# A change to a kernel

A Trainium2 kernel in raw Bass. Each change is traced through the code before it is run; then its result is given, and at the end why.

## The inputs

From the reference program:

~~~python
kernel_name = 'mk_adaln_ffn_d1_seqx_r8_a362b8'
~~~

The reference program's inputs, by name, type and shape:

~~~text
x: float32 [128, 32, 256]
itok_B_0_7: int32 [128]
fside_8xS_0: float32 [8, 32]
L0_cond_weights: float32 [8, 32, 32]
L0_ffn_gate_w: float32 [64, 256]
L0_ffn_w1: float32 [64, 176, 256]
L0_ffn_w2: float32 [64, 256, 176]
L0_ffn_w3: float32 [64, 176, 256]
L0_ffn_sw1: float32 [352, 256]
L0_ffn_sw2: float32 [256, 352]
L0_ffn_sw3: float32 [352, 256]
~~~

## The kernel

This version passes the check below. Parts that the changes do not touch are left out, as marked.

~~~python
import numpy as np
import concourse.bass as bass
from concourse import mybir
from contextlib import ExitStack
F32, I32, BF16, F16 = mybir.dt.float32, mybir.dt.int32, mybir.dt.bfloat16, mybir.dt.float16
F32R = mybir.dt.float32r
ACT, ALU, AX = mybir.ActivationFunctionType, mybir.AluOpType, mybir.AxisListType
B, C, T = 128, 32, 256
NSUB = 8
D = T
E, TOPK, INTER, CAP = 64, 6, 176, 128
SINTER = 2 * INTER
P = 128
N = B * C
NT = N // P
SPT = P // C
KD = D // P
GT = 4
NG = NT // GT
GTOK = GT * P
ROW = D + E
IH = INTER // 2
SCH = [(0, 128), (128, 128), (256, SINTER - 256)]
UNITS = 2 * len(SCH)
HTOK = GTOK // 2
EARLY = 2
NB = NG // 2
LOOPED = 3
SPG = GTOK // C
SLOTS = 4
XS = 8
LB = 16
WROW = P + 1
WRING = 3
BIG = 3.0e38
GONE = -3.0e38
FLOOR = -87.3
UNCHOSEN = 64 * 128
HALF_N = N // 2
HALF_CAP = CAP / 2 - 0.5
TO_CAP = 1.5 * 2 ** 23 * CAP
def wait(eng, sem, count):
    if not (isinstance(count, int) and count <= 0):
        eng.wait_ge(sem, count)
def wait_apart(eng, sem, count, passed):
    if not (isinstance(count, int) and count <= 0):
        eng.wait_ge(sem, count)
        eng.sem_inc(passed, 1)
def slot_of(b):
    return (b + EARLY) % 2
def build_adaln_moe(nc, x, subj, table, gate_t, w13_t, w2_t, sw13_t, sw2_t, out):
    x_rows = x.rearrange("b c t -> (b c) t").rearrange("(i p) t -> p i t", p=P)
    out_rows = out.rearrange("b c t -> (b c) t").rearrange("(i p) t -> p i t", p=P)
    ctx = ExitStack()
    with ctx:
        def sb(name, shape, dt):
            return ctx.enter_context(nc.sbuf_tensor(name, shape, dt))
        def sem(name):
            return ctx.enter_context(nc.semaphore(name))
        rows_dram = nc.dram_tensor("rows_dram", (N, ROW), F32).ap()
        acc_dram = [nc.dram_tensor(f"acc{a}_dram", (N + CAP, D), F32).ap() for a in range(2)]
# ... lines 62 to 67 left out
        sw13lo = sb("sw13lo", [P, KD, 2 * SINTER], F32R)
        sw2hi = sb("sw2hi", [P, len(SCH), D], F32R)
        sw2lo = sb("sw2lo", [P, len(SCH), D], F32R)
        gate_sb = sb("gate_sb", [P, KD, E], F32)
        subj_sb = sb("subj_sb", [P, NT], I32)
# ... lines 73 to 80 left out
        def carve(start, *shape):
            size = int(np.prod(shape))
            names = "abc"[:len(shape)]
            v = front[:, start:start + size].rearrange(
                f"p ({' '.join(names)}) -> p {' '.join(names)}", **dict(zip(names, shape)))
            return v, start + size
        ey, at = carve(0, SLOTS, D)
        ehT, at = carve(at, 2, 2, P)
# ... lines 89 to 119 left out
        def staging(i, a):
            n = GT * D
            if i < 3:
                v = back[:, (2 * i + a) * 2 * n:(2 * i + a + 1) * 2 * n].bitcast(F32)
            elif i < 5:
                v = front[:, (2 * (i - 3) + a) * n:(2 * (i - 3) + a + 1) * n]
            else:
                v = y_all[:, (2 * (i - 5) + a) * GT:(2 * (i - 5) + a + 1) * GT, :, :].rearrange("p q k c -> p (q k c)")
            return v.rearrange("p (q n) -> p q n", q=GT)
# ... lines 129 to 155 left out
        bank = [ctx.enter_context(nc.psum_tensor(f"bank{i}", [P, 512], F32)) for i in range(8)]
# ... lines 157 to 169 left out
        for name in (
# ... lines 171 to 177 left out
            "onepos_done", "oneexp_done", "payload_done", "tab_done", "tab_final", "idxf_done", "empty_done", "idx_done",
            "unit_done", "silu_done", "z_done", "zadd_done",
            "sums_started", "ri_done", "wi_done", "xt_done", "xhi_done", "xlo_done", "whi_done", "wlo_done", "h_done", "eg_done", "eh_done",
            "eht_done", "ehT_done", "ey_done", "eyrow_done",
            "hTlo_done", "half_summed", "out_stored",
        ):
            s[name] = sem(name)
        x_in = [sem(f"x_in{i}") for i in range(2)]
        wblk_in = [sem(f"wblk_in{i}") for i in range(WRING)]
        y_stored = [sem(f"y_stored{i}") for i in range(2)]
        w13_in = [sem(f"w13_in{i}") for i in range(SLOTS)]
        w2_in = [sem(f"w2_in{i}") for i in range(SLOTS)]
        xe_in = [sem(f"xe_in{i}") for i in range(XS)]
        acc_added = [sem(f"acc_added{i}") for i in range(2)]
        acc_in = [sem(f"acc_in{g}") for g in range(NG)]
        block = ctx.enter_context(nc.Block())
        def over_bodies(eng, body):
            for b in range(NB):
                body(b)
        def landed(e, slot):
            if isinstance(e, int):
                return ((e - SLOTS) // 2 + 1) * 16 if e >= SLOTS else 0
            return e * 8 - (SLOTS + slot % 2) * 8 + 16
        LATE = list(range(EARLY, NG))
        TAIL = list(range(EARLY + LOOPED, NG))
        SUMS = [0, 2, 1, *range(3, NG)]
        def piece(j):
            return j // 2 if j % 2 == 0 else None
        def piece_before(j):
            return j // 2 if j % 2 == 1 else None
        @block.sync
        def _(sp):
            for j in range(SPT):
                sp.dma_start(subj_sb[j * C:(j + 1) * C, :], subj[j:j + 1, :].to_broadcast([C, NT])).then_inc(s["subj_in"], 16)
            def load_group(g):
                sp.dma_start(x_all[:, g * GT:(g + 1) * GT, :], x_rows[:, g * GT:(g + 1) * GT, :]).then_inc(x_in[g % 2], 16)
            def store_scores(b):
                sp.wait_ge(s["score_done"], b + 1)
                sp.dma_start(rows_tiles[:, 2 * b * GT:2 * (b + 1) * GT, D:ROW],
                             scores.rearrange("p a q e -> p (a q) e")).then_inc(s["p_stored"], 16)
            def start_sum(g):
                sp.wait_ge(s["zadd_done"], g * 2 + 2)
                sp.dma_start(acc_tiles[0][:, g * GT:(g + 1) * GT, :], x_all[:, g * GT:(g + 1) * GT, :]).then_inc(s["sums_started"], 16)
            load_group(0)
            load_group(1)
            sp.dma_start(gate_sb[:, :, :], gate_t).then_inc(s["gate_in"], 16)
            sp.dma_start(sw13[:, :, :], sw13_t).then_inc(s["sw_in"], 16)
            sp.dma_start(sw2[:, 0:2, :], sw2_t[0:2 * P, :].rearrange("(m p) n -> p m n", p=P)).then_inc(s["sw_in"], 16)
            sp.dma_start(sw2[0:SCH[2][1], 2, :], sw2_t[2 * P:SINTER, :]).then_inc(s["sw_in"], 16)
            sp.wait_ge(s["pool_const"], 1)
            for a in range(2):
                sp.dma_start(acc_dram[a][N:N + CAP, :], zeros[:, :]).then_inc(s["sums_started"], 16)
            for g in range(NG):
                if g + 2 < NG:
                    sp.wait_ge(x_in[g % 2], (g // 2 + 1) * 16)
                    load_group(g + 2)
                for a in range(2):
                    if a == 1 or g in LATE:
                        sp.dma_start(acc_tiles[a][:, g * GT:(g + 1) * GT, :],
                                     zeros[:, :].unsqueeze(1).to_broadcast([P, GT, D])).then_inc(s["sums_started"], 16)
                sp.wait_ge(s["yrow_done"], g * GT + GT)
                sp.dma_start(rows_tiles[:, g * GT:(g + 1) * GT, 0:D], yrow[:, g % 2, :, :]).then_inc(y_stored[g % 2], 16)
                if g % 2 == 1 and g > 1:
                    store_scores(g // 2 - 1)
                    if g > 3:
                        start_sum(g // 2 - 2)
            store_scores(NB - 1)
            def load_w13(e, slot):
                wait(sp, s["wlo_done"], (e - SLOTS + 1) * KD)
                sp.dma_start(w13[:, slot, :, :], w13_t[bass.ds(e, 1)].rearrange("a p k n -> p (a k) n")).then_inc(w13_in[slot], 16)
            def load_w2(e, slot):
                wait(sp, s["ey_done"], e - SLOTS + 1)
                sp.dma_start(w2[:, slot, :, :], w2_t[bass.ds(e, 1)].rearrange("a p k n -> p (a k) n")).then_inc(w2_in[slot], 16)
            for slot in range(SLOTS):
                load_w13(slot, slot)
                load_w2(slot, slot)
            for g in range(2, EARLY):
                start_sum(g)
            for slot in range(2):
                load_w13(SLOTS + slot, slot)
            with sp.Fori(1, E // SLOTS - 1) as it:
                for slot in range(SLOTS):
                    load_w2(it * SLOTS + slot, slot)
                    load_w13(it * SLOTS + (slot + 2), (slot + 2) % SLOTS)
            for e in range(E - SLOTS, E):
                load_w2(e, e % SLOTS)
                if e + 2 < E:
                    load_w13(e + 2, (e + 2) % SLOTS)
            def load_sum(g, a):
                sp.dma_start(acc_sb[a][g], acc_tiles[a][:, g * GT:(g + 1) * GT, :]).then_inc(acc_in[g], 16)
            def store_result(g):
                sp.wait_ge(s["sum_done"], SUMS.index(g) + 1)
                sp.dma_start(out_rows[:, g * GT:(g + 1) * GT, :], x_all[:, g * GT:(g + 1) * GT, :]).then_inc(s["out_stored"], 16)
            sp.wait_ge(acc_added[0], E // 2 * 16)
            load_sum(0, 0)
            load_sum(2, 0)
            sp.wait_ge(acc_added[1], E // 2 * 16)
            load_sum(0, 1)
            load_sum(2, 1)
# ... lines 277 to 279 left out
            for g in range(3, NG):
                for a in range(2):
                    load_sum(g, a)
                store_result(SUMS[g - 2])
            store_result(NG - 2)
            store_result(NG - 1)
            sp.wait_ge(s["out_stored"], NG * 16)
        @block.gpsimd
        def _(pool):
            nc.gpsimd.iota(iota_p[:, :], [[1, 1]], base=0, channel_multiplier=1,
                           allow_small_or_imprecise_dtypes=True).then_inc(s["iota_done"], 1)
            nc.gpsimd.memset(ident[:, :], 1.0)
            nc.gpsimd.memset(earlier[:, :], 1.0)
# ... lines 293 to 300 left out
            def gather_weights(g):
                if g == 0:
                    pool.wait_ge(s["sel_row_done"], 1)
                wait(pool, s["yrow_done"], (g - WRING + 1) * GT)
                for q in range(GT):
                    pool.indirect_dma_start(wblk[:, g % WRING, q, :], None, table,
                                            bass.IndirectOffsetOnAxis(sel_row[:, g * GT + q:g * GT + q + 1], 0),
                                            bounds_check=SPT * NSUB * C - 1, oob_is_err=False).then_inc(wblk_in[g % WRING], 16)
            gather_weights(0)
            gather_weights(1)
# ... lines 311 to 321 left out
            nc.gpsimd.iota(iota_c[:, :, :], [[1, P], [0, TOPK]], base=0, channel_multiplier=0,
                           allow_small_or_imprecise_dtypes=True).then_inc(s["one_hot_const"], 1)
            def left_of_h(g, u):
                m = SCH[u // 2][1]
                where = (slice(0, m), u // 2, slice((u % 2) * HTOK, (u % 2 + 1) * HTOK))
                pool.wait_ge(s["hThi_done"], g * UNITS + u + 1)
                nc.gpsimd.tensor_tensor(hTlo[where], hf[0:m, u % 2, :], hThi[where].bitcast(F32),
                                        ALU.subtract).then_inc(s["hTlo_done"], 1)
            def carry_of(g):
                pool.wait_ge(s["chosen_done"], g + 1)
                wait(pool, s["carry_done"], g)
                nc.gpsimd.tensor_tensor(pair[:, :, :], chosen[:, g * GT:g * GT + 2, :], chosen[:, g * GT + 2:g * GT + 4, :],
                                        ALU.add).then_inc(s["pair_done"], 1)
                pool.wait_ge(s["pair_done"], g + 1)
                nc.gpsimd.tensor_tensor(gsum[:, :], pair[:, 0, :], pair[:, 1, :], ALU.add).then_inc(s["gsum_done"], 1)
                pool.wait_ge(s["gsum_done"], g + 1)
                nc.gpsimd.tensor_tensor(carry[:, g + 1, :], carry[:, g, :],
                                        gsum[:, :], ALU.add).then_inc(s["carry_done"], 1)
            def scores_of(b):
                pool.wait_ge(s["recip_done"], b + 1)
                wait(pool, s["p_stored"], b * 16)
                nc.gpsimd.tensor_tensor(scores[:, :, :, :], exps[:, :, :, :],
                                        rsum[:, :, :].unsqueeze(3).to_broadcast([P, 2, GT, E]),
                                        ALU.mult).then_inc(s["score_done"], 1)
            def left_of_y(g, slot):
                for k in range(KD):
                    pool.wait_ge(s["yhi_done"], g * KD + k + 1)
                    where = (slice(None), k, slice(slot * GTOK, (slot + 1) * GTOK))
                    last = nc.gpsimd.tensor_tensor(ylo[where].rearrange("p (q c) -> p q c", q=GT), y_all[:, g * GT:(g + 1) * GT, k, :],
                                                   yhi[where].bitcast(F32).rearrange("p (q c) -> p q c", q=GT), ALU.subtract)
                    last.then_inc(s["ylo_done"], 1)
# ... lines 353 to 380 left out
            pool.wait_ge(s["idx_done"], 1)
            def gather(e, slot, rounds):
                if rounds is not None:
                    pool.wait_ge(s["xt_done"], e - XS + 1)
                    pool.wait_ge(s["eh_done"], e - XS + 1)
                wait_apart(pool, s["ri_done"], e + 1, s["pool_passed"])
                pool.indirect_dma_start(xe[:, slot, :], None, rows_dram, bass.IndirectOffsetOnAxis(ri[:, slot, 0:1], 0),
                                        bounds_check=N - 1, oob_is_err=False).then_inc(xe_in[slot], 16)
            def scatter(e, slot):
                a = slot % 2
                wait(pool, acc_added[a], (e - a) // 2 * 16 if isinstance(e, int) else e * 8 - a * 8)
                wait_apart(pool, s["wi_done"], e + 1, s["pool_passed"])
                wait_apart(pool, s["eyrow_done"], e + 1, s["pool_passed"])
                pool.indirect_dma_start(acc_dram[a], bass.IndirectOffsetOnAxis(wi[:, slot, 0:1], 0), ey[:, slot, :], None,
                                        bounds_check=N + CAP - 1, oob_is_err=True, compute_op=ALU.add).then_inc(acc_added[a], 16)
            for slot in range(XS):
                gather(slot, slot, None)
# ... lines 398 to 409 left out
        def _(act):
            def load_table(function, before):
                wait(act, s["warm_done"], before)
                nc.scalar.activation(warm[:, :], zeros[:, 0:1], function).then_inc(s["warm_done"], 1)
            act.wait_ge(s["pool_const"], 1)
            load_table(ACT.Exp, 0)
            def round_shared_weights():
                act.wait_ge(s["sw_in"], 48)
                nc.scalar.copy(sw13hi[:, :, :], sw13[:, :, :])
                nc.scalar.copy(sw2hi[:, 0:2, :], sw2[:, 0:2, :])
                nc.scalar.copy(sw2hi[0:SCH[2][1], 2, :], sw2[0:SCH[2][1], 2, :]).then_inc(s["swhi_done"], 1)
            def take_rows(g, par, rounds):
                wait(act, y_stored[par], rounds * 16)
                for q in range(GT):
                    act.wait_ge(s["y_done"], g * 2 + q // 2 + 1)
                    nc.scalar.activation(yrow[:, par, q, :], y_ps[q // 2][:, q % 2, :], ACT.Identity,
                                         bias=wblk[:, g % WRING, q, P:WROW]).then_inc(s["yrow_done"], 1)
            def take_yT(g):
                for h in range(2):
                    act.wait_ge(s["yT_done"], g * 2 + h + 1)
                    nc.scalar.copy(y_all[:, bass.ds(g * GT + 2 * h, 2), :, :], yT_ps[h]).then_inc(s["ytr_done"], 1)
            def round_half_y(g, slot, k):
                act.wait_ge(s["ytr_done"], g * 2 + 2)
                nc.scalar.copy(yhi[:, k, bass.ds(slot * GTOK, GTOK)].rearrange("p (q c) -> p q c", q=GT),
                               y_all[:, bass.ds(g * GT, GT), k, :]).then_inc(s["yhi_done"], 1)
            def round_y(g, slot):
                wait(act, s["unit_done"], g * UNITS - UNITS)
                for k in range(KD):
                    round_half_y(g, slot, k)
            def exp_of(b):
                load_table(ACT.Exp, b * 2 + 1)
                act.wait_ge(s["key_done"], b * 2 + 2)
                wait(act, s["score_done"], b)
                nc.scalar.activation(exps[:, :, :, :], key[:, :, :, 0:E], ACT.Exp).then_inc(s["exp_done"], 1)
                load_table(ACT.Silu, b * 2 + 2)
            def silu(g, u):
                m = SCH[u // 2][1]
                act.wait_ge(s["unit_done"], g * UNITS + u + 1)
                wait(act, s["hf_done"], g * UNITS + u - 1)
                nc.scalar.activation(sg[0:m, u % 2, :], unit_ps[u % 2][0:m, 0, :], ACT.Silu).then_inc(s["silu_done"], 1)
            def round_h(g, u):
                m = SCH[u // 2][1]
                act.wait_ge(s["hf_done"], g * UNITS + u + 1)
                wait(act, s["z_done"], g * 2)
                nc.scalar.copy(hThi[0:m, u // 2, (u % 2) * HTOK:(u % 2 + 1) * HTOK], hf[0:m, u % 2, :]).then_inc(s["hThi_done"], 1)
            def pay(r, par, tables=None):
                if isinstance(r, int) and r == 0:
                    act.wait_ge(s["ids_done"], 1)
                act.wait_ge(s["oneexp_done"], r + 1)
                wait(act, s["tab_done"], r - 1 if tables is None else tables)
                for q in range(GT):
                    last = nc.scalar.activation(payload[:, par, q, :, :], oneexp[:, par, q, :, :], ACT.Copy,
                                                scale=ids[:, bass.ds(r * GT + q, 1)])
                last.then_inc(s["payload_done"], 1)
            def body(b):
# ... lines 465 to 472 left out
                take_yT(b * 2)
                if b < EARLY:
                    round_y(b, slot_of(b))
                if behind:
# ... lines 477 to 492 left out
                if b > 0:
                    pay(b * 2 - 2, 0)
                if b == EARLY:
                    round_y(EARLY, slot_of(EARLY))
                exp_of(b)
            over_bodies(act, body)
            def round_w(e, slot, rounds):
                act.wait_ge(w13_in[slot], (rounds + 1) * 16)
                wait(act, s["h_done"], e - 1)
                nc.scalar.copy(w13hi[slot % 2], w13[:, slot, :, :]).then_inc(s["whi_done"], 1)
            for r in range(NG - 3, NG):
                pay(r, r % 2)
            act.wait_ge(s["unit_done"], EARLY * UNITS)
            for e in range(2):
                round_w(e, e, 0)
            def take_xT(e, slot):
                act.wait_ge(s["xt_done"], e + 1)
                wait(act, s["h_done"], e - 1)
                nc.scalar.copy(xeThi[slot % 2], xeT_ps).then_inc(s["xhi_done"], 1)
            def take_h(e, slot):
                act.wait_ge(s["h_done"], e + 1)
                wait(act, s["eh_done"], e - 1)
                nc.scalar.activation(eg[:, slot % 2, :], h_ps[:, 0:INTER], ACT.Silu).then_inc(s["eg_done"], 1)
            def take_y(e, slot):
                act.wait_ge(s["ey_done"], e + 1)
                wait(act, acc_added[slot % 2], landed(e, slot))
                nc.scalar.copy(ey[:, slot, :], ey_ps).then_inc(s["eyrow_done"], 1)
            def steady(e, slot, rounds, silu_of=None, round_of=None, y_of=None):
                take_xT(e + 1, slot + 1)
                round_w(e + 1, (slot + 1) % SLOTS, rounds)
                take_h(e, slot)
                if silu_of is not None:
                    silu(*silu_of)
                if round_of is not None:
                    round_h(*round_of)
                if y_of is not None:
                    g, k = y_of
                    act.wait_ge(s["unit_done"], g * UNITS)
                    round_half_y(g, 0, k)
                take_y(e - 1, (slot - 1) % SLOTS)
            take_xT(0, 0)
            take_xT(1, 1)
            take_h(0, 0)
            for e in range(1, XS):
                steady(e, e % SLOTS, (e + 1) // SLOTS)
            with act.Fori(0, LOOPED) as it:
                for j in range(LB):
                    u, v = piece(j), piece_before(j)
                    steady(it * LB + (XS + j), j % SLOTS, it * (LB // SLOTS) + (XS + j + 1) // SLOTS,
                           (it + EARLY, u) if u is not None and u < UNITS else None,
                           (it + EARLY, v) if v is not None and v < UNITS else None,
                           (it + (EARLY + 1), j - 2 * UNITS) if 0 <= j - 2 * UNITS < KD else None)
            for e in range(E - XS, E - 1):
                steady(e, e % SLOTS, (e + 1) // SLOTS)
            take_h(E - 1, (E - 1) % SLOTS)
            take_y(E - 2, (E - 2) % SLOTS)
            take_y(E - 1, (E - 1) % SLOTS)
            def round_tail(i):
                for k in range(KD):
                    act.wait_ge(s["h_done"], E)
                    wait(act, s["unit_done"], (TAIL[i] - 1) * UNITS if i > 1 else 0)
                    round_half_y(TAIL[i], i % 2, k)
            if len(TAIL) > 1:
                round_tail(1)
            for i, g in enumerate(TAIL):
                silu(g, 0)
                for u in range(1, UNITS):
                    silu(g, u)
                    round_h(g, u - 1)
                if i + 2 < len(TAIL):
                    round_tail(i + 2)
                round_h(g, UNITS - 1)
        @block.vector
        def _(dve):
            for j in range(SPT):
                last = nc.vector.memset(block_row[j * C:(j + 1) * C, :], float(j * (NSUB * C - C)))
            last.then_inc(s["block_row_done"], 1)
            dve.wait_ge(s["block_row_done"], 1)
            dve.wait_ge(s["iota_done"], 1)
            nc.vector.tensor_tensor(row_base[:, :], block_row[:, :], iota_p[:, :], ALU.add).then_inc(s["row_base_done"], 1)
            dve.wait_ge(s["subj_in"], SPT * 16)
            nc.vector.tensor_scalar(subj_row[:, :], subj_sb[:, :], float(C), None, ALU.mult).then_inc(s["subj_row_done"], 1)
            dve.wait_ge(s["subj_row_done"], 1)
            dve.wait_ge(s["row_base_done"], 1)
            nc.vector.tensor_tensor(sel_row[:, :], subj_row[:, :], row_base[:, 0:1].to_broadcast([P, NT]),
                                    ALU.add).then_inc(s["sel_row_done"], 1)
            def shifted_logits(g, par, b):
                dve.wait_ge(s["lg_done"], g + 1)
                nc.vector.tensor_reduce(rowmax[:, :], lg_ps, AX.X, ALU.max).then_inc(s["rowmax_done"], 1)
                dve.wait_ge(s["rowmax_done"], g + 1)
                wait(dve, s["exp_done"], b)
                k64 = key[:, par, :, 0:E]
                nc.vector.tensor_tensor(k64, lg_ps, rowmax[:, :].unsqueeze(2).to_broadcast([P, GT, E]),
                                        ALU.subtract).then_inc(s["shift_done"], 1)
                dve.wait_ge(s["shift_done"], g + 1)
                nc.vector.tensor_scalar(k64, k64, FLOOR, None, ALU.max).then_inc(s["key_done"], 1)
# ... lines 589 to 600 left out
            def sums_of(b):
                dve.wait_ge(s["exp_done"], b + 1)
                nc.vector.tensor_reduce(esum[:, :, :], exps[:, :, :, :], AX.X, ALU.add).then_inc(s["esum_done"], 1)
                dve.wait_ge(s["esum_done"], b + 1)
                wait(dve, s["score_done"], b)
                nc.vector.reciprocal(rsum[:, :, :], esum[:, :, :]).then_inc(s["recip_done"], 1)
            def slots_of(r):
                dve.wait_ge(s["pos_done"], r + 1)
                nc.vector.tensor_tensor(slot1[:, :, :], pos_ps, slot0[:, :].unsqueeze(1).to_broadcast([P, GT, E]),
                                        ALU.add).then_inc(s["slot1_done"], 1)
                dve.wait_ge(s["slot1_done"], r + 1)
                nc.vector.scalar_tensor_tensor(slotv[:, :, :], pos_ps, float(CAP - UNCHOSEN), slot1[:, :, :],
                                               ALU.is_lt, ALU.mult).then_inc(s["slotv_done"], 1)
# ... lines 614 to 623 left out
            def one_hot_pos(r, par, tables=None):
                dve.wait_ge(s["code_done"], r + 1)
                wait(dve, s["tab_done"], r - 1 if tables is None else tables)
                for q in range(GT):
                    last = nc.vector.tensor_tensor(onepos[:, par, q, :, :], iota_c[:, :, :],
                                            pos_h[:, q, 0:TOPK].unsqueeze(1).to_broadcast([P, P, TOPK]),
                                            ALU.is_equal)
                last.then_inc(s["onepos_done"], 1)
            def one_hot_exp(r, par, payloads=None):
                wait(dve, s["payload_done"], r - 1 if payloads is None else payloads)
                for q in range(GT):
                    last = nc.vector.tensor_tensor(oneexp[:, par, q, :, :], iota_e[:, :, :],
                                                   exp_h[:, q, 0:TOPK].unsqueeze(1).to_broadcast([P, E, TOPK]),
                                                   ALU.is_equal)
                last.then_inc(s["oneexp_done"], 1)
            def gated(g, u):
                m = SCH[u // 2][1]
                dve.wait_ge(s["silu_done"], g * UNITS + u + 1)
                wait(dve, s["hTlo_done"], g * UNITS + u - 1)
                wait(dve, s["hThi_done"], g * UNITS + u - 1)
                nc.vector.tensor_tensor(hf[0:m, u % 2, :], sg[0:m, u % 2, :], unit_ps[u % 2][0:m, 1, :],
                                        ALU.mult).then_inc(s["hf_done"], 1)
            def left_of_y(g, slot, k):
                where = (slice(None), k, slice(slot * GTOK, (slot + 1) * GTOK))
                dve.wait_ge(s["yhi_done"], g * KD + (k + 1))
                nc.vector.tensor_tensor(ylo[where].rearrange("p (q c) -> p q c", q=GT), y_all[:, bass.ds(g * GT, GT), k, :],
                                        yhi[where].bitcast(F32).rearrange("p (q c) -> p q c", q=GT),
                                        ALU.subtract).then_inc(s["ylo_done"], 1)
            def left_of_h(g, u):
                m = SCH[u // 2][1]
                where = (slice(0, m), u // 2, slice((u % 2) * HTOK, (u % 2 + 1) * HTOK))
                dve.wait_ge(s["hThi_done"], g * UNITS + u + 1)
                nc.vector.tensor_tensor(hTlo[where], hf[0:m, u % 2, :], hThi[where].bitcast(F32),
                                        ALU.subtract).then_inc(s["hTlo_done"], 1)
            def add_half(g, h):
                dve.wait_ge(s["z_done"], g * 2 + h + 1)
                xh = x_all[:, bass.ds(g * GT + 2 * h, 2), :]
                nc.vector.tensor_tensor(xh, xh, z_ps[h], ALU.add).then_inc(s["zadd_done"], 1)
            def add_shared(g):
                for h in range(2):
                    add_half(g, h)
# ... lines 665 to 716 left out
            def left_of_w(e, slot, k):
                dve.wait_ge(s["whi_done"], e + 1)
                nc.vector.tensor_tensor(w13lo[slot % 2][:, k, :], w13[:, slot, k, :], w13hi[slot % 2].bitcast(F32)[:, k, :],
                                        ALU.subtract).then_inc(s["wlo_done"], 1)
            def read_index(e, slot, rounds):
                wait(dve, xe_in[slot], rounds * 16)
                nc.vector.tensor_copy(ri[:, slot, :], idx_read[:, bass.ds(e, 1)]).then_inc(s["ri_done"], 1)
            def write_index(e, slot):
                wait(dve, acc_added[slot % 2], landed(e, slot))
                nc.vector.tensor_copy(wi[:, slot, :], idx_write[:, bass.ds(e, 1)]).then_inc(s["wi_done"], 1)
            def indices():
                dve.wait_ge(s["tab_final"], 1)
                nc.vector.tensor_scalar(idxf[:, :], tab_ps, float(HALF_N), None, ALU.add).then_inc(s["idxf_done"], 1)
                nc.vector.tensor_scalar(empty[:, :], cnt_ps, iota_p[:, 0:1], dump_p[:, 0:1], ALU.is_le, ALU.mult).then_inc(s["empty_done"], 1)
                dve.wait_ge(s["idxf_done"], 1)
                nc.vector.tensor_copy(idx_read[:, :], idxf[:, :])
                dve.wait_ge(s["empty_done"], 1)
                nc.vector.tensor_tensor(idx_write[:, :], empty[:, :], idxf[:, :], ALU.add).then_inc(s["idx_done"], 1)
                dve.wait_ge(s["idx_done"], 1)
# ... lines 736 to 755 left out
            def left_of_x(e, slot):
                dve.wait_ge(s["xhi_done"], e + 1)
                nc.vector.tensor_tensor(xeTlo[slot % 2], xeT_ps, xeThi[slot % 2].bitcast(F32),
                                        ALU.subtract).then_inc(s["xlo_done"], 1)
            def score_h(e, slot):
                dve.wait_ge(s["eg_done"], e + 1)
                wait(dve, s["eht_done"], e - 1)
                nc.vector.scalar_tensor_tensor(eh[:, slot % 2, :], eg[:, slot % 2, :], xe[:, slot, bass.ds(e + D, 1)],
                                               h_ps[:, INTER:2 * INTER], ALU.mult, ALU.mult).then_inc(s["eh_done"], 1)
            def take_hT(e, slot):
                dve.wait_ge(s["eht_done"], e + 1)
                wait(dve, s["ey_done"], e - 1)
                nc.vector.tensor_copy(ehT[0:IH, slot % 2, :, :], ehT_ps).then_inc(s["ehT_done"], 1)
            def steady(e, slot, rounds, more=True, following=True, gate_of=None, left_of=None, add_of=None, y_of=None):
                take_hT(e - 1, (slot - 1) % XS)
                if following:
                    left_of_x(e + 1, (slot + 1) % XS)
                    left_of_w(e + 1, (slot + 1) % SLOTS, 0)
                write_index(e, slot % SLOTS)
                score_h(e, slot)
                if gate_of is not None:
                    gated(*gate_of)
                if left_of is not None:
                    left_of_h(*left_of)
                if add_of is not None:
                    add_half(*add_of)
                if y_of is not None:
                    left_of_y(*y_of)
                if following:
                    left_of_w(e + 1, (slot + 1) % SLOTS, 1)
                if more:
                    read_index(e + XS, slot, rounds + 1)
            left_of_x(0, 0)
            left_of_x(1, 1)
            score_h(0, 0)
            read_index(XS, 0, 1)
            for e in range(1, XS):
                steady(e, e, 0)
            with dve.Fori(0, LOOPED) as it:
                for j in range(LB):
                    u, v = piece(j), piece_before(j)
                    steady(it * LB + (XS + j), j % XS, it * (LB // XS) + (XS + j) // XS,
                           gate_of=(it + EARLY, u) if u is not None and u < UNITS else None,
                           left_of=(it + EARLY, v) if v is not None and v < UNITS else None,
                           add_of=(it + EARLY, v - UNITS) if v is not None and v >= UNITS else None,
                           y_of=(it + (EARLY + 1), 0, j - 2 * UNITS - 1) if 0 <= j - 2 * UNITS - 1 < KD else None)
            for e in range(E - XS, E):
                steady(e, e % XS, e // XS, False, e + 1 < E)
            take_hT(E - 1, (E - 1) % XS)
            def combine(g):
                mine = x_all[:, g * GT:(g + 1) * GT, :]
                dve.wait_ge(acc_in[g], 32)
                if g in LATE:
                    dve.wait_ge(s["zadd_done"], g * 2 + 2)
                    nc.vector.tensor_tensor(mine, mine, acc_sb[0][g], ALU.add).then_inc(s["half_summed"], 1)
                    dve.wait_ge(s["half_summed"], LATE.index(g) + 1)
                    nc.vector.tensor_tensor(mine, mine, acc_sb[1][g], ALU.add).then_inc(s["sum_done"], 1)
                else:
                    nc.vector.tensor_tensor(mine, acc_sb[0][g], acc_sb[1][g], ALU.add).then_inc(s["sum_done"], 1)
            def left_of_tail(i):
                for k in range(KD):
                    left_of_y(TAIL[i], i % 2, k)
            if len(TAIL) > 1:
                left_of_tail(1)
            to_sum = iter(SUMS)
            gated(TAIL[0], 0)
            for i, g in enumerate(TAIL):
                for u in range(1, UNITS):
                    gated(g, u)
                    left_of_h(g, u - 1)
                    if i > 0 and u == 1:
                        add_half(TAIL[i - 1], 1)
                    if i > 0 and u in (2, 4):
                        combine(next(to_sum))
                if i + 2 < len(TAIL):
                    left_of_tail(i + 2)
                left_of_h(g, UNITS - 1)
                combine(next(to_sum))
                if i + 1 < len(TAIL):
                    gated(TAIL[i + 1], 0)
                    add_half(g, 0)
            add_shared(NG - 1)
            for g in to_sum:
                combine(g)
        @block.tensor
        def _(pe):
            mm = nc.tensor.matmul
            pe.wait_ge(s["pool_const"], 1)
            mm(tab_ps, zeros_h[:, :], zeros_h[:, 0:E], start=True, stop=False)
            def rows(g, par, rounds):
                pe.wait_ge(wblk_in[g % WRING], (g // WRING + 1) * GT * 16)
                pe.wait_ge(x_in[par], (rounds + 1) * 16)
                for h in range(2):
                    wait(pe, s["yrow_done"], g * GT + 2 * h - 2)
                    if par == 0:
                        wait(pe, s["zadd_done"], rounds * 2 + h - 3)
                    for q in range(2 * h, 2 * h + 2):
                        last = mm(y_ps[h][:, q % 2, :], wblk[:, g % WRING, q, 0:P],
                                  x_all[:, bass.ds(g * GT + q, 1), :].rearrange("p a n -> p (a n)"), start=True, stop=True)
                    last.then_inc(s["y_done"], 1)
            def turn_rows(g, par):
                for h in range(2):
                    pe.wait_ge(s["yrow_done"], g * GT + 2 * h + 2)
                    wait(pe, s["ytr_done"], g * 2 + h - 1)
                    for q in range(2):
                        for k in range(KD):
                            last = nc.tensor.transpose(yT_ps[h][:, q, k, :], yrow[:, par, 2 * h + q, k * P:(k + 1) * P], ident[:, :])
                    last.then_inc(s["yT_done"], 1)
            def logits(g, par):
                if isinstance(g, int) and g == 0:
                    pe.wait_ge(s["gate_in"], 16)
                wait(pe, s["shift_done"], g)
                wait(pe, s["slotv_done"], g - 1)
                for q in range(GT):
                    pe.wait_ge(s["ytr_done"], g * 2 + q // 2 + 1)
                    for k in range(KD):
                        last = mm(lg_ps[:, q, :], y_all[:, g * GT + q, k, :], gate_sb[:, k, :], start=(k == 0), stop=(k == KD - 1))
                last.then_inc(s["lg_done"], 1)
            def positions(r, par):
                pe.wait_ge(s["carry_done"], r + 1)
                if isinstance(r, int) and r == NG - 1:
                    pe.wait_ge(s["slotv_done"], r)
                else:
                    wait(pe, s["shift_done"], r + 2)
                grp = chosen[:, bass.ds(r * GT, GT), :]
                mm(pos_ps, earlier[:, :], grp, start=True, stop=False)
                mm(pos_ps, mark[:, :], grp, start=False, stop=False)
                for q in range(GT - 1):
                    mm(pos_ps[:, q + 1:GT, :], ones[:, :], chosen[:, bass.ds(r * GT + q, 1), :].to_broadcast([P, GT - 1 - q, E]),
                       start=False, stop=False)
                mm(pos_ps, ones[:, :], carry[:, bass.ds(r, 1), :].to_broadcast([P, GT, E]), start=False, stop=True).then_inc(s["pos_done"], 1)
            def table_of(r, par):
                pe.wait_ge(s["onepos_done"], r + 1)
                pe.wait_ge(s["payload_done"], r + 1)
                for q in range(GT):
                    for k in range(TOPK):
                        last = mm(tab_ps, onepos[:, par, q, :, k], payload[:, par, q, :, k], start=False, stop=False)
                last.then_inc(s["tab_done"], 1)
            def unit(g, u, slot):
                lo, m = SCH[u // 2]
                pe.wait_ge(s["ylo_done"], g * KD + KD)
                wait(pe, s["hf_done"], g * UNITS + u - 1)
                for w in range(2):
                    cols = slice(w * SINTER + lo, w * SINTER + lo + m)
                    n = 0
                    for k in range(KD):
                        for wt, y in ((sw13hi, yhi), (sw13hi, ylo), (sw13lo, yhi)):
                            last = mm(unit_ps[u % 2][0:m, w, :], wt[:, k, cols], y[:, k, bass.ds(slot * GTOK + (u % 2) * HTOK, HTOK)],
                                      start=(n == 0), stop=(n == 3 * KD - 1))
                            n += 1
                last.then_inc(s["unit_done"], 1)
            def down_half(g, h, before):
                wait(pe, s["zadd_done"], g * 2 + h - 1)
                if before is not None:
                    wait(pe, s["yrow_done"], before * GT + 2 * h + 2)
                pe.wait_ge(s["hTlo_done"], g * UNITS + (UNITS - 1) + h)
                for q in range(2):
                    tok = (2 * h + q) * P
                    n = 0
                    for c, (lo, m) in enumerate(SCH):
                        for ht, wt in ((hThi, sw2hi), (hThi, sw2lo), (hTlo, sw2hi)):
                            last = mm(z_ps[h][:, q, :], ht[0:m, c, tok:tok + P], wt[0:m, c, :],
                                      start=(n == 0), stop=(n == 3 * len(SCH) - 1))
                            n += 1
                last.then_inc(s["z_done"], 1)
            def down(g, before):
                for h in range(2):
                    down_half(g, h, before)
# ... lines 924 to 926 left out
                def fill(u):
                    if shared:
                        if b == 1 and u == 0:
                            pe.wait_ge(s["swlo_done"], 1)
                        unit(b - 1, u, slot_of(b - 1))
# ... lines 932 to 963 left out
            table_of(NG - 1, 1)
            mm(tab_ps, zeros_h[:, :], zeros_h[:, 0:E], start=False, stop=True)
            mm(cnt_ps, ones[:, :], carry[:, NG, :], start=True, stop=True).then_inc(s["tab_final"], 1)
            def x_turn(e, slot):
                wait(pe, s["xlo_done"], e)
                for k in range(KD):
                    last = nc.tensor.transpose(xeT_ps[:, k, :], xe[:, slot, k * P:(k + 1) * P], ident[:, :])
                last.then_inc(s["xt_done"], 1)
            def up(e, slot):
                pe.wait_ge(s["xlo_done"], e + 1)
                wait(pe, s["eh_done"], e)
                n = 0
                i = slot % 2
                for k in range(KD):
                    pe.wait_ge(s["wlo_done"], e * KD + (k + 1))
                    for xt, wt in ((xeThi, w13hi), (xeThi, w13lo), (xeTlo, w13hi)):
                        last = mm(h_ps, xt[i][:, k, :], wt[i][:, k, :], start=(n == 0), stop=(n == 3 * KD - 1))
                        n += 1
                last.then_inc(s["h_done"], 1)
            def h_turn(e, slot):
                pe.wait_ge(s["eh_done"], e + 1)
                wait(pe, s["ehT_done"], e)
                for k in range(2):
                    last = nc.tensor.transpose(ehT_ps[:, k, :], eh[:, slot % 2, k * IH:(k + 1) * IH], ident[:, :])
                last.then_inc(s["eht_done"], 1)
            def down_e(e, slot, rounds):
                pe.wait_ge(w2_in[slot], (rounds + 1) * 16)
                pe.wait_ge(s["ehT_done"], e + 1)
                wait(pe, s["eyrow_done"], e)
                for k in range(2):
                    last = mm(ey_ps, ehT[0:IH, slot % 2, k, :], w2[:, slot, k, :], start=(k == 0), stop=(k == 1))
                last.then_inc(s["ey_done"], 1)
            def steady(e, slot, rounds_before, rounds_next, g=None, n=None):
                pe.wait_ge(xe_in[(slot + 1) % XS], (rounds_next + 1) * 16)
                x_turn(e + 1, (slot + 1) % XS)
                h_turn(e - 1, (slot - 1) % XS)
                up(e, slot)
                if n is not None:
                    if n < UNITS:
                        unit(g, n, 0)
                    else:
                        down_half(g, n - UNITS, None)
                down_e(e - 1, (slot - 1) % SLOTS, rounds_before)
            pe.wait_ge(s["idx_done"], 1)
            for e in range(2):
                pe.wait_ge(xe_in[e], 16)
                x_turn(e, e)
            up(0, 0)
            for e in range(1, XS):
                steady(e, e, (e - 1) // SLOTS, (e + 1) // XS)
            with pe.Fori(0, LOOPED) as it:
                for j in range(LB):
                    e = XS + j
                    steady(it * LB + e, j % XS, it * (LB // SLOTS) + (e - 1) // SLOTS, it * (LB // XS) + (e + 1) // XS,
                           it + EARLY, piece(j))
            for e in range(E - XS, E - 1):
                steady(e, e % XS, (e - 1) // SLOTS, (e + 1) // XS)
            e = E - 1
            h_turn(e - 1, (e - 1) % XS)
            up(e, e % XS)
            down_e(e - 1, (e - 1) % SLOTS, E // SLOTS - 1)
            h_turn(e, e % XS)
            down_e(e, e % SLOTS, E // SLOTS - 1)
            unit(TAIL[0], 0, 0)
            for i, g in enumerate(TAIL):
                for u in range(1, UNITS):
                    unit(g, u, i % 2)
                if i + 1 < len(TAIL):
                    unit(TAIL[i + 1], 0, (i + 1) % 2)
                down(g, None)
def kernel(x, itok_B_0_7, fside_8xS_0, L0_cond_weights, L0_ffn_gate_w, L0_ffn_w1, L0_ffn_w2, L0_ffn_w3,
           L0_ffn_sw1, L0_ffn_sw2, L0_ffn_sw3):
    import concourse.bacc as bacc
    from concourse.bass_utils import run_bass_kernel_spmd
    w1, w3, w2 = np.asarray(L0_ffn_w1), np.asarray(L0_ffn_w3), np.asarray(L0_ffn_w2)
    up = np.concatenate([w1, w3], axis=1)
    weights, side = np.asarray(L0_cond_weights), np.asarray(fside_8xS_0)
    table = np.zeros((SPT, NSUB, C, WROW), np.float32)
    for j in range(SPT):
        table[j, :, :, j * C:(j + 1) * C] = weights
        table[j, :, :, P] = side
    lay = {
        "x": np.asarray(x),
        "subj": np.asarray(itok_B_0_7).reshape(NT, SPT).T,
# ... lines 1048 to 1053 left out
    }
    nc = bacc.Bacc("TRN2", target_bir_lowering=False, num_devices=1)
    arrays, aps = {}, {}
    for name, a in lay.items():
        a = np.ascontiguousarray(a)
        arrays[name] = a
        aps[name] = nc.dram_tensor(name, a.shape, mybir.dt.from_np(a.dtype), kind="ExternalInput").ap()
    aps["out"] = nc.dram_tensor("out", (B, C, T), F32, kind="ExternalOutput").ap()
    build_adaln_moe(nc, **aps)
    r = run_bass_kernel_spmd(nc, [arrays], core_ids=[0])
    return r.results[0]["out"]
~~~

## The check

Each version is built for the chip and then run in the instruction-level simulator with its race detector on. The run must end, and the outputs must be finite and agree with the reference within bounds. A version can fail by a data race, a semaphore race, a deadlock, NaN or inf, wrong values, a read of memory that it has not written, or a refusal by the build. The simulator fills memory that was never written with NaN and refuses most reads of bytes that still belong to an earlier tile.

## Change 1, to the kernel above

~~~diff
--- before.py
+++ after.py
@@ -23,13 +23,15 @@
 SCH = [(0, 128), (128, 128), (256, SINTER - 256)]
 UNITS = 2 * len(SCH)
 HTOK = GTOK // 2
-EARLY = 2
+EARLY = 1
 NB = NG // 2
-LOOPED = 3
+LOOPED = 4
 SPG = GTOK // C
 SLOTS = 4
 XS = 8
-LB = 16
+LB = 24
+PER_LB = 2
+PIECES = UNITS + 2
 WROW = P + 1
 WRING = 3
 BIG = 3.0e38
@@ -202,9 +204,17 @@
         TAIL = list(range(EARLY + LOOPED, NG))
         SUMS = [0, 2, 1, *range(3, NG)]
         def piece(j):
-            return j // 2 if j % 2 == 0 else None
+            return (j // 3 * 2 + j % 3) if j % 3 < 2 else None
         def piece_before(j):
-            return j // 2 if j % 2 == 1 else None
+            return piece(j - 1) if j > 0 else None
+        def unit_at(it, p, units=True):
+            if p is None or (p % PIECES < UNITS) != units:
+                return None
+            return it * PER_LB + (EARLY + p // PIECES), p % PIECES - (0 if units else UNITS)
+        def rows_at(it, p):
+            if p is None or p % PIECES < UNITS:
+                return None
+            return it * PER_LB + (EARLY + 1 + p // PIECES), p % PIECES - UNITS
         @block.sync
         def _(sp):
             for j in range(SPT):
@@ -221,6 +231,7 @@
             load_group(0)
             load_group(1)
             sp.dma_start(gate_sb[:, :, :], gate_t).then_inc(s["gate_in"], 16)
+            sp.wait_ge(wblk_in[0], GT * 16)
             sp.dma_start(sw13[:, :, :], sw13_t).then_inc(s["sw_in"], 16)
             sp.dma_start(sw2[:, 0:2, :], sw2_t[0:2 * P, :].rearrange("(m p) n -> p m n", p=P)).then_inc(s["sw_in"], 16)
             sp.dma_start(sw2[0:SCH[2][1], 2, :], sw2_t[2 * P:SINTER, :]).then_inc(s["sw_in"], 16)
@@ -239,7 +250,7 @@
                 sp.dma_start(rows_tiles[:, g * GT:(g + 1) * GT, 0:D], yrow[:, g % 2, :, :]).then_inc(y_stored[g % 2], 16)
                 if g % 2 == 1 and g > 1:
                     store_scores(g // 2 - 1)
-                    if g > 3:
+                    if g > 3 and g // 2 - 2 < EARLY:
                         start_sum(g // 2 - 2)
             store_scores(NB - 1)
             def load_w13(e, slot):
@@ -535,15 +546,14 @@
             take_h(0, 0)
             for e in range(1, XS):
                 steady(e, e % SLOTS, (e + 1) // SLOTS)
-            with act.Fori(0, LOOPED) as it:
+            with act.Fori(0, LOOPED // PER_LB) as it:
                 for j in range(LB):
-                    u, v = piece(j), piece_before(j)
                     steady(it * LB + (XS + j), j % SLOTS, it * (LB // SLOTS) + (XS + j + 1) // SLOTS,
-                           (it + EARLY, u) if u is not None and u < UNITS else None,
-                           (it + EARLY, v) if v is not None and v < UNITS else None,
-                           (it + (EARLY + 1), j - 2 * UNITS) if 0 <= j - 2 * UNITS < KD else None)
+                           silu_of=unit_at(it, piece(j)), round_of=unit_at(it, piece_before(j)), y_of=rows_at(it, piece(j)))
             for e in range(E - XS, E - 1):
-                steady(e, e % SLOTS, (e + 1) // SLOTS)
+                n = e - (E - XS)
+                steady(e, e % SLOTS, (e + 1) // SLOTS, silu_of=(TAIL[0], n) if n < UNITS else None,
+                       round_of=(TAIL[0], n - 1) if 0 < n <= UNITS else None)
             take_h(E - 1, (E - 1) % SLOTS)
             take_y(E - 2, (E - 2) % SLOTS)
             take_y(E - 1, (E - 1) % SLOTS)
@@ -552,9 +562,9 @@
                     act.wait_ge(s["h_done"], E)
                     wait(act, s["unit_done"], (TAIL[i] - 1) * UNITS if i > 1 else 0)
                     round_half_y(TAIL[i], i % 2, k)
-            if len(TAIL) > 1:
-                round_tail(1)
-            for i, g in enumerate(TAIL):
+            round_tail(1)
+            round_tail(2)
+            for i, g in list(enumerate(TAIL))[1:]:
                 silu(g, 0)
                 for u in range(1, UNITS):
                     silu(g, u)
@@ -780,7 +790,7 @@
                 if add_of is not None:
                     add_half(*add_of)
                 if y_of is not None:
-                    left_of_y(*y_of)
+                    left_of_y(y_of[0], 0, y_of[1])
                 if following:
                     left_of_w(e + 1, (slot + 1) % SLOTS, 1)
                 if more:
@@ -791,16 +801,16 @@
             read_index(XS, 0, 1)
             for e in range(1, XS):
                 steady(e, e, 0)
-            with dve.Fori(0, LOOPED) as it:
+            with dve.Fori(0, LOOPED // PER_LB) as it:
                 for j in range(LB):
-                    u, v = piece(j), piece_before(j)
                     steady(it * LB + (XS + j), j % XS, it * (LB // XS) + (XS + j) // XS,
-                           gate_of=(it + EARLY, u) if u is not None and u < UNITS else None,
-                           left_of=(it + EARLY, v) if v is not None and v < UNITS else None,
-                           add_of=(it + EARLY, v - UNITS) if v is not None and v >= UNITS else None,
-                           y_of=(it + (EARLY + 1), 0, j - 2 * UNITS - 1) if 0 <= j - 2 * UNITS - 1 < KD else None)
+                           gate_of=unit_at(it, piece(j)), left_of=unit_at(it, piece_before(j)),
+                           add_of=unit_at(it, piece_before(j), False), y_of=rows_at(it, piece_before(j)))
             for e in range(E - XS, E):
-                steady(e, e % XS, e // XS, False, e + 1 < E)
+                n = e - (E - XS)
+                steady(e, e % XS, e // XS, False, e + 1 < E, gate_of=(TAIL[0], n) if n < UNITS else None,
+                       left_of=(TAIL[0], n - 1) if 0 < n <= UNITS else None,
+                       add_of=(TAIL[0], 0) if n == PIECES - 1 else None)
             take_hT(E - 1, (E - 1) % XS)
             def combine(g):
                 mine = x_all[:, g * GT:(g + 1) * GT, :]
@@ -808,18 +818,18 @@
                 if g in LATE:
                     dve.wait_ge(s["zadd_done"], g * 2 + 2)
                     nc.vector.tensor_tensor(mine, mine, acc_sb[0][g], ALU.add).then_inc(s["half_summed"], 1)
-                    dve.wait_ge(s["half_summed"], LATE.index(g) + 1)
+                    dve.wait_ge(s["half_summed"], [late for late in SUMS if late in LATE].index(g) + 1)
                     nc.vector.tensor_tensor(mine, mine, acc_sb[1][g], ALU.add).then_inc(s["sum_done"], 1)
                 else:
                     nc.vector.tensor_tensor(mine, acc_sb[0][g], acc_sb[1][g], ALU.add).then_inc(s["sum_done"], 1)
             def left_of_tail(i):
                 for k in range(KD):
                     left_of_y(TAIL[i], i % 2, k)
-            if len(TAIL) > 1:
-                left_of_tail(1)
+            left_of_tail(1)
+            left_of_tail(2)
             to_sum = iter(SUMS)
-            gated(TAIL[0], 0)
-            for i, g in enumerate(TAIL):
+            gated(TAIL[1], 0)
+            for i, g in list(enumerate(TAIL))[1:]:
                 for u in range(1, UNITS):
                     gated(g, u)
                     left_of_h(g, u - 1)
@@ -848,7 +858,7 @@
                 for h in range(2):
                     wait(pe, s["yrow_done"], g * GT + 2 * h - 2)
                     if par == 0:
-                        wait(pe, s["zadd_done"], rounds * 2 + h - 3)
+                        wait(pe, s["zadd_done"], min(rounds * 2 + h - 3, EARLY * 2))
                     for q in range(2 * h, 2 * h + 2):
                         last = mm(y_ps[h][:, q % 2, :], wblk[:, g % WRING, q, 0:P],
                                   x_all[:, bass.ds(g * GT + q, 1), :].rearrange("p a n -> p (a n)"), start=True, stop=True)
@@ -993,16 +1003,15 @@
                 for k in range(2):
                     last = mm(ey_ps, ehT[0:IH, slot % 2, k, :], w2[:, slot, k, :], start=(k == 0), stop=(k == 1))
                 last.then_inc(s["ey_done"], 1)
-            def steady(e, slot, rounds_before, rounds_next, g=None, n=None):
+            def steady(e, slot, rounds_before, rounds_next, unit_of=None, down_of=None):
                 pe.wait_ge(xe_in[(slot + 1) % XS], (rounds_next + 1) * 16)
                 x_turn(e + 1, (slot + 1) % XS)
                 h_turn(e - 1, (slot - 1) % XS)
                 up(e, slot)
-                if n is not None:
-                    if n < UNITS:
-                        unit(g, n, 0)
-                    else:
-                        down_half(g, n - UNITS, None)
+                if unit_of is not None:
+                    unit(*unit_of, 0)
+                if down_of is not None:
+                    down_half(*down_of, None)
                 down_e(e - 1, (slot - 1) % SLOTS, rounds_before)
             pe.wait_ge(s["idx_done"], 1)
             for e in range(2):
@@ -1011,21 +1020,24 @@
             up(0, 0)
             for e in range(1, XS):
                 steady(e, e, (e - 1) // SLOTS, (e + 1) // XS)
-            with pe.Fori(0, LOOPED) as it:
+            with pe.Fori(0, LOOPED // PER_LB) as it:
                 for j in range(LB):
                     e = XS + j
                     steady(it * LB + e, j % XS, it * (LB // SLOTS) + (e - 1) // SLOTS, it * (LB // XS) + (e + 1) // XS,
-                           it + EARLY, piece(j))
+                           unit_at(it, piece(j)), unit_at(it, piece(j), False))
             for e in range(E - XS, E - 1):
-                steady(e, e % XS, (e - 1) // SLOTS, (e + 1) // XS)
+                n = e - (E - XS)
+                steady(e, e % XS, (e - 1) // SLOTS, (e + 1) // XS, (TAIL[0], n) if n < UNITS else None,
+                       (TAIL[0], n - UNITS) if n >= UNITS else None)
             e = E - 1
             h_turn(e - 1, (e - 1) % XS)
             up(e, e % XS)
             down_e(e - 1, (e - 1) % SLOTS, E // SLOTS - 1)
             h_turn(e, e % XS)
             down_e(e, e % SLOTS, E // SLOTS - 1)
-            unit(TAIL[0], 0, 0)
-            for i, g in enumerate(TAIL):
+            down_half(TAIL[0], 1, None)
+            unit(TAIL[1], 0, 1)
+            for i, g in list(enumerate(TAIL))[1:]:
                 for u in range(1, UNITS):
                     unit(g, u, i % 2)
                 if i + 1 < len(TAIL):
~~~

### Trace

1. The hunks, in order.
 - Constants: EARLY 2→1, LOOPED 3→4, LB 16→24, new PER_LB=2 and PIECES=8.
 - `piece`, `piece_before`, `unit_at`, `rows_at`: which shared-FFN piece rides with which expert.
 - SP: a wait on `wblk_in[0]` for 64 before the `sw13` load; `start_sum` limited to groups below EARLY.
 - ACT: two loop trips; group 5 silu and rounding ride with experts 56..62; `round_tail(1)` and `round_tail(2)` come first; the tail starts at i=1.
 - DVE: the same for `gated`, `left_of_h`, `add_half`, `left_of_y`; the `half_summed` index follows SUMS.
 - PE: the `zadd_done` wait in `rows` is capped; `steady` takes `unit_of` and `down_of`; group 5 units move into the last experts; `down_half(5, 1)` follows them.

2. Sizes. N=4096, NT=32, NG=8, KD=2, UNITS=6. LATE becomes 1..7 and TAIL stays [5,6,7]. Experts: 8 + 2*24 + 8 = 64. LB is a multiple of SLOTS and XS, so `j % SLOTS` and `j % XS` stay right, and the round terms grow by 6 and 3 per trip. Last trip, last j: e = 24+8+23 = 55. The counts fit.

3. Pieces. j=0,1,3,4,6,7 give 0..5; j=9,10 give 6,7; j=12,13,15,16,18,19 give 8..13; j=21,22 give 14,15. `unit_at` maps 8 to group it*2+2, u 0. Trip 0 does groups 1,2; trip 1 does groups 3,4. Piece 15 at j=22 is followed up at j=23, so nothing crosses a back edge. Group 0 remains for the bodies, and group 5 for the last experts.

4. Is the y rounding ready and safe? Body 0 rounds group 0 into slot_of(0)=1; body 1 rounds group 1 into slot 0, which the loop uses. ACT at j=9 gets `rows_at` = (2, 0) and waits `unit_done` 12, reached by unit(1,5) at j=7. It makes `yhi_done` 5, and DVE at j=10 waits g*KD+k+1 = 5. k=1 follows at j=10 and 11. PE at j=12 waits `ylo_done` 6. Trip 1, j=21,22 rounds group 5, `yhi_done` 11 and 12. The `left_of_y(y_of[0], 0, y_of[1])` argument order matches (g, slot, k).

5. Can consecutive units on one expert step close a cycle? At j=4 PE runs unit(1,3), which needs `hf_done` 6+3-1=8, meaning gated(1,1) from j=1. ACT does silu(1,3), which needs that unit, and then round_h(1,2), whose hf comes from j=3. DVE does gated(1,3), which needs `hTlo_done` 8: six from group 0, plus left_of_h(1,0) and (1,1) at j=1 and 2. Then left_of_h(1,2) waits for round_h(1,2), which ACT issues without needing gated(1,3). No cycle.

6. Down halves. j=9: down_half(1,0) waits `hTlo_done` 11, left_of_h(1,4) at j=7, and `zadd_done` 1. j=10: half 1 waits 12, met at j=8. DVE adds at j=10 and 11. round_h(2,0) at j=13 waits `z_done` 4, which PE made at j=10. hThi and hTlo are therefore not overwritten early.

7. Last experts. PE e=56..61 runs unit(5,0..5), and e=62 runs down_half(5,0), waiting `hTlo_done` 35. DVE at e=61 does left_of_h(5,4), the 35th. Could DVE at e=61 be waiting on PE at e=62? Its gated(5,5) needs silu(5,5), and that needs unit(5,5) in PE step 61; left_of_h(5,4) needs round_h(5,4) in ACT step 61. PE step 62 already needs DVE step 61 for `wlo_done`, so the order is the same. ACT and DVE finish u=5 at e=62. DVE e=63 adds (5,0), waiting `z_done` 11, from PE step 62.

8. Tail. PE down_half(5,1) needs hTlo 36 and zadd 10, the latter from j=23 of trip 1. Then unit(6,0) on slot 1 waits `ylo_done` 14. ACT round_tail(1) waits `h_done` 64; group 0's units read slot 1 in the bodies, and ACT passed `unit_done` 6 earlier. round_tail(2) writes slot 0 after `unit_done` (7-1)*6=36, all of group 5. DVE overwrites ylo after `yhi_done`, so it inherits both orders. unit(7,0) uses slot 0, as rounded.

9. Adds and sums. add_half(5,1) comes at i=1, u=1; (6,0) at the end of i=1; (6,1) at i=2, u=1; group 7 last. down_half(6,1) waits zadd 12, which does not depend on it. Combines: 0, 2, then 1; 3, 4, then 5; finally 6, 7. Each has its zadd count: 5 needs 12, 6 needs 14, 7 needs 16. `half_summed` order [2,1,3,4,5,6,7] gives 2 the count 1 and group 1 the count 2, matching issue order. SP stores follow SUMS and need only loads already issued.

10. `sums_started`: before, 2+8+6 zero fills and 2 group sums = 18; now 2+8+7+1 = 18. Group 1 now starts from zeros in acc0 and takes the late combine, where x plus shared is added once. Its value is kept. The removed start_sum(1) took a wait on zadd 4 with it; SP still waits `score_done` 4 before `load_w13(0, 0)`, and group 1 shared work sits in slot 0, used through the expert loop as before. Placement of the front and back views is partly left out.

11. rows cap. Group 4 waits min(1,2)=1 and min(2,2)=2; group 6 waits 2 and 2, where uncapped 3 and 4 would never come, since group 1 adds occur in the expert loop. Only group 0 uses z_ps during the bodies, so 2 covers it.

12. New SP wait. Four gathers of group 0 give exactly 64. Pool needs `sel_row_done`, DVE needs `subj_in`, already issued. Can gather 3 also meet this wait? It waits `yrow_done` 4, reached only after PE saw `wblk_in[0]` at 64, so group 0 alone meets it. The Trainium skill's DMA page asks for the full count of 16 per DMA, which 64 is. No cycle is visible either.

13. PSUM: z_ps and unit_ps halves are 2 x 256 fp32, one bank each. unit(2,0) at j=12 reuses unit_ps[0] after `hf_done` 11, past gated(1,4). z_ps[0] is rewritten after its `zadd_done`. Groups before and inside the last experts use the same bank guards as the loop.

14. Handover. Pool presumably takes group 0's hTlo in the bodies (partly left out: body); DVE begins with group 1, behind `z_done` 2, which itself needs hTlo 6. The bodies' use of EARLY is only partly printed, and the pool expert loop is not.

15. Weighing. No printed line fails. The riskiest new access is the rewrite of yhi/ylo slot 0 for group 7, closed by `wait(act, s["unit_done"], (TAIL[i] - 1) * UNITS ...)` at 36. Remaining risk lies in lines not shown. The forecast is a pass.

Verdict before the run: it passes the check (chance of passing: 85 in 100).

### Result

The version passed the check.

## Why change 1 passed

A near version deadlocked:

~~~text
DeadlockException: Deadlock detected!
simulate(): machine quiescent with 6 timeline(s) still parked — deadlock:
  Core 0: DVE waits for an instruction of its own.
  The program has branches, so an instruction said to be still to come may never run.
  Core 0: DVE is stuck at I-3865 (TensorTensor, kernel.py:824): half_summed (Sem176) is 1 and must be >= 2. DVE I-3876 (TensorTensor, kernel.py:822) would add 1, but comes 6 instructions after this wait, on the same engine; 5 more instructions would add to it.
[cut]
~~~

From that version to this one:

~~~diff
--- before.py
+++ after.py
@@ -563,9 +563,7 @@
                     wait(act, s["unit_done"], (TAIL[i] - 1) * UNITS if i > 1 else 0)
                     round_half_y(TAIL[i], i % 2, k)
-            if len(TAIL) > 1:
-                round_tail(1)
-            for i, g in enumerate(TAIL):
-                if i == 0:
-                    continue
+            round_tail(1)
+            round_tail(2)
+            for i, g in list(enumerate(TAIL))[1:]:
                 silu(g, 0)
                 for u in range(1, UNITS):
@@ -821,5 +819,5 @@
                     dve.wait_ge(s["zadd_done"], g * 2 + 2)
                     nc.vector.tensor_tensor(mine, mine, acc_sb[0][g], ALU.add).then_inc(s["half_summed"], 1)
-                    dve.wait_ge(s["half_summed"], LATE.index(g) + 1)
+                    dve.wait_ge(s["half_summed"], [late for late in SUMS if late in LATE].index(g) + 1)
                     nc.vector.tensor_tensor(mine, mine, acc_sb[1][g], ALU.add).then_inc(s["sum_done"], 1)
                 else:
@@ -828,11 +826,9 @@
                 for k in range(KD):
                     left_of_y(TAIL[i], i % 2, k)
-            if len(TAIL) > 1:
-                left_of_tail(1)
+            left_of_tail(1)
+            left_of_tail(2)
             to_sum = iter(SUMS)
             gated(TAIL[1], 0)
-            for i, g in enumerate(TAIL):
-                if i == 0:
-                    continue
+            for i, g in list(enumerate(TAIL))[1:]:
                 for u in range(1, UNITS):
                     gated(g, u)
@@ -1042,7 +1038,5 @@
             down_half(TAIL[0], 1, None)
             unit(TAIL[1], 0, 1)
-            for i, g in enumerate(TAIL):
-                if i == 0:
-                    continue
+            for i, g in list(enumerate(TAIL))[1:]:
                 for u in range(1, UNITS):
                     unit(g, u, i % 2)
~~~

The code sets the rule. DVE runs in order, so inside `combine` its wait on `half_summed` may ask only for increments it has already issued. `combine` follows `SUMS` = [0, 2, 1, 3, ...]. With `EARLY = 2`, group 1 was not in `LATE`, so `LATE.index(g) + 1` happened to match the order of the late sums. With `EARLY = 1`, `LATE` is [1, ..., 7]. Group 2 is the first late sum, yet the old index asks for 2.

The near version ran exactly that. Its message gives `half_summed` as 1 where at least 2 is needed, and names a DVE add 6 instructions later. That later add is likely the one in `combine(1)`; the "5 more" then fit groups 3 to 7. The passing line indexes `[late for late in SUMS if late in LATE]`, which gives group 2 the count 1 and group 1 the count 2.

The near version's tail loops also skipped i=0, and with it the old `round_tail(i + 2)` and `left_of_tail(i + 2)` for group 7. `unit(7, 0, 0)` would then wait for `ylo_done` 16 that nothing produces. That second stall does not appear in the printed part of the message, which is cut after the DVE entry. The explicit `round_tail(2)` and `left_of_tail(2)` supply it, behind `unit_done` 36.

On a chip. No chip run of this version is shown, and a pass in the simulator leaves that open.

The trace in hindsight. The forecast was right. Step 9 decided it, recounting the `half_summed` order as [2, 1, 3, 4, 5, 6, 7] with group 2 at 1 and group 1 at 2; step 8 closed the rounding of group 7 at `unit_done` 36. Step 9's remark on the SP stores, step 11's on `z_ps`, the bank layout in step 13 and the body handover in step 14 rested partly on left-out lines. The pass settles for the simulator that those lines fit the new `EARLY`, including the capped `zadd_done` wait and the added `wblk_in[0]` wait.

To carry over. When a constant changes which groups belong to a list, recount every semaphore wait whose value is a position in that list against the order in which the same engine issues the increments. When a loop's first trip is moved elsewhere, list the look-ahead work that trip did for later groups.
